# A change to a kernel

A Trainium2 kernel in Tile for eight cores. Each change is traced through the code before it is run; then its result is given, and at the end why.

## The inputs

From the reference program:

~~~python
kernel_name = 'mk_recurrent_d1_jaxref_r4_265dea'
~~~

The reference program's inputs, by name, type and shape, before any split over the cores:

~~~text
L0_attn_x: bfloat16 [8, 512, 256]
L0_attn_W_qkv: bfloat16 [256, 768]
L0_attn_b_qkv: bfloat16 [768]
L0_attn_W_proj: bfloat16 [256, 256]
L0_attn_b_proj: bfloat16 [256]
L0_ffn_gate_w: bfloat16 [7, 256]
L0_ffn_expert_bias: bfloat16 [7]
L0_ffn_sw1: bfloat16 [256, 256]
L0_ffn_sb1: bfloat16 [256]
L0_ffn_sw2: bfloat16 [256, 256]
L0_ffn_sb2: bfloat16 [256]
L0_ffn_rw1: bfloat16 [7, 256, 256]
L0_ffn_rb1: bfloat16 [7, 256]
L0_ffn_rw2: bfloat16 [7, 256, 256]
L0_ffn_rb2: bfloat16 [7, 256]
~~~

## The kernel

This version passes the check below.

~~~python
import concourse.bass as bass
import concourse.tile as tile
from concourse import mybir
from concourse.libnrt import (
    PhysicalAddress,
    get_dma_mask_from_physical,
    logical_to_physical_core_id,
)
from concourse.masks import make_identity
F32 = mybir.dt.float32
BF16 = mybir.dt.bfloat16
AF = mybir.ActivationFunctionType
ALU = mybir.AluOpType
AX = mybir.AxisListType
PSUM = bass.MemoryType.PSUM
DRAM = bass.MemoryType.DRAM
DIAGS = [0, 1, 2, 4, 8, 16, 32, 64, 128, 256]
ND = 10
NEG = -1.0e30
POOL_PRODUCTS = [(0, 0), (0, 1), (1, 9), (1, 0), (1, 1)]
def input_shard_spec():
    return {"L0_attn_x": (("core_a", "core_b", "hbm"), None, None)}
def kernel(tc: tile.TileContext, ins: dict, outs: list) -> None:
    nc = tc.nc
    V, A, P, T, S = nc.vector, nc.scalar, nc.gpsimd, nc.tensor, nc.sync
    x_d = ins["L0_attn_x"]
    wqkv_d, bqkv_d = ins["L0_attn_W_qkv"], ins["L0_attn_b_qkv"]
    wp_d, bp_d = ins["L0_attn_W_proj"], ins["L0_attn_b_proj"]
    gate_d, eb_d = ins["L0_ffn_gate_w"], ins["L0_ffn_expert_bias"]
    sw1_d, sb1_d = ins["L0_ffn_sw1"], ins["L0_ffn_sb1"]
    sw2_d, sb2_d = ins["L0_ffn_sw2"], ins["L0_ffn_sb2"]
    rw1_d, rb1_d = ins["L0_ffn_rw1"], ins["L0_ffn_rb1"]
    rw2_d, rb2_d = ins["L0_ffn_rw2"], ins["L0_ffn_rb2"]
    out_d = outs[0]
    with (
        tc.tile_pool(name="const", bufs=1) as cp,
        tc.tile_pool(name="work", bufs=1) as wp,
        tc.tile_pool(name="rot", bufs=2) as rp,
        tc.tile_pool(name="dram", bufs=1, space=DRAM) as dp,
        tc.tile_pool(name="psg", bufs=3, space=PSUM) as pg,
        tc.tile_pool(name="psh", bufs=3, space=PSUM) as ph,
        tc.tile_pool(name="pso", bufs=2, space=PSUM) as po,
        tc.manual_schedule(
            engines={
                mybir.EngineType.Activation,
                mybir.EngineType.DVE,
                mybir.EngineType.Pool,
                mybir.EngineType.SP,
                mybir.EngineType.PE,
            }
        ),
    ):
        x = wp.tile([128, 4, 256], BF16, name="x")
        xv = x_d[0].rearrange("(b p) c -> p b c", p=128)
        grow = cp.tile([14, 128], BF16, name="grow")
        rows = cp.tile([20, 128], BF16, name="rows")
        wqkv = cp.tile([128, 2, 768], BF16, name="wqkv")
        wqkv_v = wqkv_d.rearrange("(k p) n -> p k n", p=128)
        w1 = cp.tile([128, 16, 256], BF16, name="w1")
        w2 = cp.tile([128, 16, 256], BF16, name="w2")
        wpr = cp.tile([128, 2, 256], BF16, name="wpr")
        bvb = cp.tile([128, 2], BF16, name="bvb")
        rw1v = rw1_d.rearrange("e (k p) h -> p (e k) h", p=128)
        rw2v = rw2_d.rearrange("e (k p) h -> p (e k) h", p=128)
        S.dma_start(out=x[:, 0:2], in_=xv[:, 0:2])
        S.dma_start(out=x[:, 2:4], in_=xv[:, 2:4])
        S.dma_start(out=grow[:], in_=gate_d.rearrange("e (k p) -> (e k) p", p=128))
        S.dma_start(out=wqkv[:, 0], in_=wqkv_v[:, 0])
        S.dma_start(out=wqkv[:, 1], in_=wqkv_v[:, 1])
        S.dma_start(out=rows[0:4], in_=bqkv_d[0:512].rearrange("(r p) -> r p", p=128))
        S.dma_start(out=w1[:, 14:16], in_=sw1_d.rearrange("(k p) h -> p k h", p=128))
        S.dma_start(out=w1[:, 0:6], in_=rw1v[:, 0:6])
        with nc.allow_non_contiguous_dma("256 bias elements"):
            for a in range(2):
                S.dma_start(
                    out=bvb[:, a : a + 1],
                    in_=bqkv_d[512:768].rearrange("(h a d o) -> a d h o", a=2, d=8, o=1)[a],
                )
        for a in range(2):
            S.dma_start(
                out=wpr[:, a], in_=wp_d.rearrange("(h a d) c -> a d h c", a=2, d=8)[a]
            )
        S.dma_start(out=w1[:, 6:14], in_=rw1v[:, 6:14])
        S.dma_start(out=w2[:, 14:16], in_=sw2_d.rearrange("(k p) h -> p k h", p=128))
        S.dma_start(out=w2[:, 0:14], in_=rw2v[:, 0:14])
        b2 = cp.tile([128, 256], BF16, name="b2")
        bp = cp.tile([128, 256], BF16, name="bp")
        ident = cp.tile([128, 128], BF16, name="ident")
        V.memset(ident[:], 0.0)
        P.affine_select(
            out=ident[:],
            in_=ident[:],
            pattern=[[-1, 128]],
            compare_op=ALU.not_equal,
            fill=1.0,
            base=0,
            channel_multiplier=1,
        )
        ident = ident[:]
        ebias = cp.tile([128, 7], BF16, name="ebias")
        P.dma_start(out=ebias[:], in_=eb_d[:].partition_broadcast(128))
        P.dma_start(out=rows[4:18], in_=rb1_d.rearrange("e (k p) -> (e k) p", p=128))
        P.dma_start(out=rows[18:20], in_=sb1_d[:].rearrange("(k p) -> k p", p=128))
        warm = cp.tile([128, 512], BF16, name="warm")
        V.memset(warm[:], 0.0)
        eps = cp.tile([128, 1], F32, name="eps")
        V.memset(eps[:], 1e-5)
        dummy = cp.tile([128, 1], F32, name="dummy")
        A.activation(out=dummy[:], in_=eps[:], func=AF.Sqrt)
        ones = cp.tile([128, 128], BF16, name="ones")
        V.memset(ones[:], 1.0)
        kT = wp.tile([128, 2, 768], BF16, name="kT")
        V.memset(kT[:, :, 0:256], 0.0)
        vs = wp.tile([128, 8, 4, 256], BF16, name="vs")
        V.memset(vs[0:64, 5:8, 0, :], 0.0)
        v_dr = dp.tile([520, 256], BF16, name="v_dr")
        S.dma_start(out=v_dr[0:8], in_=warm[0:8, 0:256])
        V.memset(b2[:], 0.0)
        V.memset(bp[:], 0.0)
        S.dma_start(out=b2[0:7], in_=rb2_d[:, :])
        S.dma_start(out=b2[7:8], in_=sb2_d[:].rearrange("(o c) -> o c", o=1))
        S.dma_start(out=bp[0:1], in_=bp_d[:].rearrange("(o c) -> o c", o=1))
        L = wp.tile([128, 4, 8], F32, name="L")
        comb = wp.tile([128, 4, 8], BF16, name="comb")
        V.memset(L[:], NEG)
        combT = wp.tile([128, 512], BF16, name="combT")
        V.memset(combT[:], 0.0)
        V.memset(comb[:], 1.0)
        warm_ps = ph.tile([128, 512], F32, name="warm_ps", tag="h")
        for _ in range(5):
            T.matmul(warm_ps[:], lhsT=warm[:, 0:128], rhs=warm[:], start=True, stop=True)
        hsel = cp.tile([128, 8], BF16, name="hsel")
        P.memset(hsel[:], 1.0)
        P.affine_select(
            out=hsel[:], in_=hsel[:], pattern=[[-16, 8]], compare_op=ALU.is_ge,
            fill=0.0, base=0, channel_multiplier=1,
        )
        P.affine_select(
            out=hsel[:], in_=hsel[:], pattern=[[16, 8]], compare_op=ALU.is_ge,
            fill=0.0, base=15, channel_multiplier=-1,
        )
        maskn = cp.tile([128, 2, ND, 16], BF16, name="maskn")
        P.memset(maskn[:], 0.0)
        for i, d in enumerate(DIAGS):
            if d == 0:
                continue
            if d >= 128:
                P.memset(maskn[:, 0 : (2 if d == 256 else 1), i], NEG)
            else:
                P.affine_select(
                    out=maskn[:, 0, i],
                    in_=maskn[:, 0, i],
                    pattern=[[0, 16]],
                    compare_op=ALU.is_ge,
                    fill=NEG,
                    base=-d,
                    channel_multiplier=1,
                )
        stats = wp.tile([128, 4, 6], F32, name="stats")
        mv = wp.tile([128, 4, 2], F32, name="mv")
        rstd = wp.tile([128, 4], F32, name="rstd")
        xn = wp.tile([128, 4, 256], BF16, name="xn")
        xT = wp.tile([128, 2, 512], BF16, name="xT")
        xnT = wp.tile([128, 2, 512], BF16, name="xnT")
        cols = cp.tile([128, 20], F32, name="cols")
        gT = cp.tile([128, 7, 2], BF16, name="gT")
        bv = cp.tile([128, 2], F32, name="bv")
        xT_ps = po.tile([128, 2, 512], BF16, name="xT_ps", tag="f")
        for b in range(4):
            for k in range(2):
                T.transpose(
                    xT_ps[:, k, b * 128 : (b + 1) * 128], x[:, b, k * 128 : (k + 1) * 128], ident
                )
        g_ps = po.tile([128, 14], BF16, name="g_ps", tag="f")
        T.transpose(g_ps[:], grow[:], ident[0:14, 0:14])
        T.matmul(warm_ps[:], lhsT=warm[:, 0:128], rhs=warm[:], start=True, stop=True)
        rsd = [slice(0, 2), slice(2, 4)]
        def root(g):
            A.activation(out=rstd[:, rsd[g]], in_=mv[:, rsd[g], 1], func=AF.Sqrt, bias=eps[:])
        def normalize(g):
            V.reciprocal(out=rstd[:, rsd[g]], in_=rstd[:, rsd[g]])
            for b in (2 * g, 2 * g + 1):
                V.tensor_scalar(
                    out=xn[:, b],
                    in0=x[:, b],
                    scalar1=mv[:, b, 0:1],
                    scalar2=rstd[:, b : b + 1],
                    op0=ALU.subtract,
                    op1=ALU.mult,
                )
        def transpose_xn(g):
            xnT_ps = pg.tile([128, 2, 256], BF16, name="xnT_ps", tag="g")
            for b in range(2):
                for k in range(2):
                    T.transpose(
                        xnT_ps[:, k, b * 128 : (b + 1) * 128],
                        xn[:, g * 2 + b, k * 128 : (k + 1) * 128],
                        ident,
                    )
            V.tensor_copy(out=xnT[:, :, g * 256 : (g + 1) * 256], in_=xnT_ps[:])
        V.bn_stats(out=stats[:, 0], in_=x[:, 0])
        V.bn_stats(out=stats[:, 1], in_=x[:, 1])
        V.bn_aggr(out=mv[:, 0], in_=stats[:, 0])
        V.bn_aggr(out=mv[:, 1], in_=stats[:, 1])
        root(0)
        V.bn_stats(out=stats[:, 2], in_=x[:, 2])
        normalize(0)
        V.bn_stats(out=stats[:, 3], in_=x[:, 3])
        V.bn_aggr(out=mv[:, 2], in_=stats[:, 2])
        V.bn_aggr(out=mv[:, 3], in_=stats[:, 3])
        A.copy(out=xT[:, 0], in_=xT_ps[:, 0])
        A.copy(out=gT[:].rearrange("p e k -> p (e k)"), in_=g_ps[:])
        A.copy(out=xT[:, 1], in_=xT_ps[:, 1])
        root(1)
        transpose_xn(0)
        normalize(1)
        lg_ps = po.tile([128, 5, 7], F32, name="lg_ps", tag="f")
        for b in range(4):
            for k in range(2):
                T.matmul(
                    lg_ps[:, b],
                    lhsT=xT[:, k, b * 128 : (b + 1) * 128],
                    rhs=gT[:, :, k],
                    start=k == 0,
                    stop=k == 1,
                )
        for k in range(2):
            T.matmul(lg_ps[:, 4], lhsT=ones[:], rhs=gT[:, :, k], start=k == 0, stop=k == 1)
        lg = wp.tile([128, 5, 7], F32, name="lg")
        r1 = wp.tile([128, 4, 7], F32, name="r1")
        r2 = wp.tile([128, 4, 7], F32, name="r2")
        m8 = wp.tile([128, 4, 8], F32, name="m8")
        th = wp.tile([128, 4], F32, name="th")
        wt = wp.tile([128, 4], F32, name="wt")
        bc47 = lambda ap: ap.unsqueeze(2).to_broadcast([128, 4, 7])
        A.copy(out=lg[:], in_=lg_ps[:])
        A.activation(out=dummy[:], in_=eps[:], func=AF.Gelu)
        P.tensor_tensor(
            out=r1[:],
            in0=lg[:, 4].unsqueeze(1).to_broadcast([128, 4, 7]),
            in1=bc47(mv[:, :, 0]),
            op=ALU.mult,
        )
        P.tensor_tensor(out=r1[:], in0=lg[:, 0:4], in1=r1[:], op=ALU.subtract)
        P.tensor_tensor(out=r1[:], in0=r1[:], in1=bc47(rstd[:]), op=ALU.mult)
        P.tensor_tensor(
            out=L[:, :, 0:7],
            in0=r1[:],
            in1=ebias[:].unsqueeze(1).to_broadcast([128, 4, 7]),
            op=ALU.add,
        )
        qT = wp.tile([128, 2, 512], BF16, name="qT")
        cols_ps = po.tile([128, 20], BF16, name="cols_ps", tag="f")
        T.transpose(cols_ps[:], rows[:], ident[0:20, 0:20])
        def project_v(h):
            ps = ph.tile([128, 2, 256], F32, name="v_ps", tag="h")
            for j in range(2):
                b = h * 2 + j
                for k in range(2):
                    T.matmul(
                        ps[:, j],
                        lhsT=xnT[:, k, b * 128 : (b + 1) * 128],
                        rhs=wqkv[:, k, 512:768],
                        start=k == 0,
                        stop=k == 1,
                    )
            return ps
        def keep_v(h, ps):
            A.copy(
                out=vs[:, 0, h * 2 : h * 2 + 2].rearrange("p j (d h) -> p j d h", h=16),
                in_=ps[:].rearrange("p j (h d) -> p j d h", d=16),
            )
        def project_qk(which, h):
            ps = pg.tile([128, 2, 256], F32, name="qk_ps", tag="g")
            for a in range(2):
                for k in range(2):
                    c0 = which * 256 + a * 128
                    T.matmul(
                        ps[:, a],
                        lhsT=wqkv[:, k, c0 : c0 + 128],
                        rhs=xnT[:, k, h * 256 : (h + 1) * 256],
                        start=k == 0,
                        stop=k == 1,
                    )
            for a in range(2):
                bcol = cols[:, which * 2 + a : 1 + which * 2 + a]
                if which == 0:
                    A.activation(
                        out=qT[:, a, h * 256 : (h + 1) * 256],
                        in_=ps[:, a],
                        func=AF.Identity,
                        bias=bcol,
                    )
                else:
                    V.tensor_scalar(
                        out=kT[:, a, (h + 1) * 256 : (h + 2) * 256],
                        in0=ps[:, a],
                        scalar1=bcol,
                        scalar2=None,
                        op0=ALU.add,
                    )
        v0 = project_v(0)
        V.tensor_copy(out=cols[:], in_=cols_ps[:])
        transpose_xn(1)
        for b in range(4):
            V.max(out=m8[:, b], in_=L[:, b])
        V.tensor_tensor(out=th[:], in0=m8[:, :, 0], in1=m8[:, :, 1], op=ALU.subtract)
        project_qk(0, 0)
        project_qk(1, 0)
        A.activation(out=th[:], in_=th[:], func=AF.Tanh, scale=0.5)
        keep_v(0, v0)
        project_qk(0, 1)
        project_qk(1, 1)
        keep_v(1, project_v(1))
        V.tensor_tensor(out=r1[:], in0=L[:, :, 0:7], in1=bc47(m8[:, :, 0]), op=ALU.is_ge)
        V.tensor_tensor(out=r2[:], in0=L[:, :, 0:7], in1=bc47(m8[:, :, 1]), op=ALU.is_ge)
        V.tensor_scalar(
            out=wt[:], in0=th[:], scalar1=-0.5, scalar2=0.5, op0=ALU.mult, op1=ALU.add
        )
        V.tensor_tensor(out=r1[:], in0=r1[:], in1=bc47(th[:]), op=ALU.mult)
        V.tensor_tensor(out=r2[:], in0=r2[:], in1=bc47(wt[:]), op=ALU.mult)
        V.tensor_copy(out=bv[:], in_=bvb[:])
        V.tensor_tensor(out=comb[:, :, 0:7], in0=r1[:], in1=r2[:], op=ALU.add)
        def shift_v(i):
            d = DIAGS[i]
            if d < 16:
                S.dma_start(
                    out=vs[:, i],
                    in_=v_dr[8 - d : 520 - d].rearrange("(b p) c -> p b c", p=128),
                )
            else:
                S.dma_start(out=vs[d:128, i], in_=vs[0 : 128 - d, 0])
                S.dma_start(out=vs[0:d, i, 1:4], in_=vs[128 - d : 128, 0, 0:3])
        sc = []
        for g in range(2):
            sc_g = pg.tile([128, 2, ND, 16], F32, name="sc", tag="g")
            sc.append(sc_g)
        T.matmul(
            sc[0][:].rearrange("p b d h -> p (b d h)"),
            lhsT=ident,
            rhs=maskn[:].rearrange("p b d h -> p (b d h)"),
            start=True,
            stop=False,
            skip_group_check=True,
        )
        prods = {}
        def product(g, i):
            d = DIAGS[i]
            lo = max(g * 256, d // 128 * 128)
            hi = (g + 1) * 256
            on_pool = (g, i) in POOL_PRODUCTS
            pr = rp.tile([128, 2, 256], BF16, name="pr", tag="prp" if on_pool else "pr", bufs=6)
            (P if on_pool else V).tensor_tensor(
                out=pr[:, :, 0 : hi - lo],
                in0=qT[:, :, lo:hi],
                in1=kT[:, :, 256 + lo - d : 256 + hi - d],
                op=ALU.mult,
            )
            prods[g, i] = pr, lo, hi
        def score(g, i):
            if (g, i) not in prods:
                product(g, i)
            pr, lo, hi = prods[g, i]
            for b in range(lo // 128, hi // 128):
                for a in range(2):
                    T.matmul(
                        sc[g][:, b - g * 2, i, a * 8 : (a + 1) * 8],
                        lhsT=pr[:, a, b * 128 - lo : (b + 1) * 128 - lo],
                        rhs=hsel[:],
                        start=g > 0,
                        stop=True,
                        skip_group_check=True,
                    )
        hT = wp.tile([128, 8, 2, 512], BF16, name="hT")
        bc = wp.tile([128, 7, 512], BF16, name="bc")
        def first_layer(e, j):
            bcol = 18 if e == 7 else 4 + 2 * e
            ps = ph.tile([128, 512], F32, name="h_ps", tag="h")
            for k in range(2):
                T.matmul(
                    ps[:],
                    lhsT=w1[:, 2 * e + k, j * 128 : (j + 1) * 128],
                    rhs=xnT[:, k],
                    start=k == 0,
                    stop=k == 1,
                )
            A.activation(
                out=hT[:, e, j], in_=ps[:], func=AF.Gelu, bias=cols[:, bcol + j : bcol + j + 1]
            )
        def gate(e, engine):
            engine.tensor_tensor(
                out=hT[:, e],
                in0=hT[:, e],
                in1=bc[:, e].unsqueeze(1).to_broadcast([128, 2, 512]),
                op=ALU.mult,
            )
        sxs = []
        def before_exp(g):
            mx = rp.tile([128, 2, 16], F32, name="mx", tag="mx")
            V.tensor_reduce(
                out=mx[:], in_=sc[g][:].rearrange("p b d h -> p b h d"), axis=AX.X, op=ALU.max
            )
            sx = rp.tile([128, 2, ND, 16], F32, name="sx", tag="sx")
            V.tensor_tensor(
                out=sx[:],
                in0=sc[g][:],
                in1=mx[:].unsqueeze(2).to_broadcast([128, 2, ND, 16]),
                op=ALU.subtract,
            )
            sxs.append(sx)
        for i in POOL_PRODUCTS:
            product(*i)
        cT_ps = po.tile([8, 512], BF16, name="cT_ps", tag="f")
        comb_dr = dp.tile([7, 512], BF16, name="comb_dr")
        S.dma_start(out=v_dr[8:520].rearrange("(b p) c -> p b c", p=128), in_=vs[:, 0])
        shift_v(7)
        shift_v(6)
        def load_bc(lo, hi):
            S.dma_start(
                out=bc[:, lo:hi].rearrange("p e t -> p (e t)"),
                in_=comb_dr[lo:hi].rearrange("e t -> (e t)").partition_broadcast(128),
            )
        first_layer(7, 0)
        for b in range(4):
            T.transpose(cT_ps[:, b * 128 : (b + 1) * 128], comb[:, b], ident)
        A.copy(out=combT[0:8], in_=cT_ps[:])
        S.dma_start(out=comb_dr[:], in_=combT[0:7])
        shift_v(5)
        shift_v(1)
        shift_v(2)
        load_bc(0, 2)
        shift_v(3)
        load_bc(2, 4)
        shift_v(4)
        load_bc(4, 7)
        for i in (2, 3, 4, 5, 6, 7, 8):
            product(0, i)
        for i in (2, 3):
            product(1, i)
        score(0, 2)
        score(0, 3)
        score(0, 0)
        first_layer(7, 1)
        score(0, 4)
        score(0, 5)
        score(0, 6)
        first_layer(0, 0)
        score(0, 7)
        score(0, 8)
        score(0, 1)
        before_exp(0)
        first_layer(0, 1)
        for i in (4, 5, 6, 7, 8):
            product(1, i)
        score(1, 2)
        score(1, 3)
        first_layer(1, 0)
        score(1, 9)
        score(1, 4)
        first_layer(1, 1)
        score(1, 5)
        score(1, 6)
        first_layer(2, 0)
        score(1, 7)
        score(1, 8)
        score(1, 0)
        score(1, 1)
        before_exp(1)
        first_layer(2, 1)
        gate(1, P)
        gate(2, P)
        gate(0, V)
        wn = wp.tile([128, 4, ND, 16], BF16, name="wn")
        for g in range(2):
            A.activation(out=sxs[g][:], in_=sxs[g][:], func=AF.Exp, scale=0.25)
        for g in range(2):
            sx = sxs[g]
            sm = rp.tile([128, 2, 16], F32, name="sm", tag="sm")
            V.tensor_reduce(
                out=sm[:], in_=sx[:].rearrange("p b d h -> p b h d"), axis=AX.X, op=ALU.add
            )
            V.reciprocal(out=sm[:], in_=sm[:])
            V.tensor_tensor(
                out=wn[:, g * 2 : g * 2 + 2],
                in0=sx[:],
                in1=sm[:].unsqueeze(2).to_broadcast([128, 2, ND, 16]),
                op=ALU.mult,
            )
        avT = wp.tile([128, 2, 512], BF16, name="avT")
        s_all = []
        tsls = [slice(b * 128, (b + 1) * 128) for b in range(4)]
        def weighted_values(b):
            prod = rp.tile([128, ND, 256], BF16, name="prod", tag="prod", bufs=4)
            wb = lambda i0, i1: (
                wn[:, b, i0:i1].unsqueeze(2).to_broadcast([128, i1 - i0, 16, 16])
            )
            v4 = lambda ap: ap.rearrange("p i (d h) -> p i d h", h=16)
            for i0, i1 in ((0, 4), (4, 8)):
                V.tensor_tensor(
                    out=v4(prod[:, i0:i1]), in0=v4(vs[:, i0:i1, b]), in1=wb(i0, i1), op=ALU.mult
                )
            V.tensor_tensor(out=prod[:, 0:4], in0=prod[:, 0:4], in1=prod[:, 4:8], op=ALU.add)
            terms = [0, 1, 2, 3]
            for i, back in ((8, 1), (9, 2)):
                if b >= back:
                    terms.append(i)
                    V.tensor_tensor(
                        out=v4(prod[:, i : i + 1]),
                        in0=v4(vs[:, 0:1, b - back]),
                        in1=wb(i, i + 1),
                        op=ALU.mult,
                    )
            prods[b] = prod, terms
        def sum_values(b):
            prod, terms = prods[b]
            ps = pg.tile([128, 2, 128], F32, name="av_ps", tag="g")
            for a in range(2):
                for i in terms:
                    T.matmul(
                        ps[:, a],
                        lhsT=prod[:, i, a * 128 : (a + 1) * 128],
                        rhs=ident,
                        start=i == 0,
                        stop=i == terms[-1],
                    )
            for a in range(2):
                A.activation(
                    out=avT[:, a, tsls[b]], in_=ps[:, a], func=AF.Identity, bias=bv[:, a : a + 1]
                )
        def project_out(b):
            s_ps = (pg if b == 3 else ph).tile(
                [128, 256], F32, name="s_ps", tag="g" if b == 3 else "h"
            )
            for a in range(2):
                T.matmul(
                    s_ps[:], lhsT=avT[:, a, tsls[b]], rhs=wpr[:, a], start=a == 0, stop=False
                )
            T.matmul(s_ps[:], lhsT=ones[:], rhs=bp[:], start=False, stop=True)
            s_all.append(s_ps)
        o = wp.tile([128, 4, 256], BF16, name="o")
        every = wp.tile([128, 4, 8, 256], BF16, name="every")
        f_all = []
        def open_second(h):
            f_ps = po.tile([128, 2, 256], F32, name="f_ps", tag="f")
            f_all.append(f_ps)
            for j in range(2):
                T.matmul(
                    f_ps[:, j],
                    lhsT=combT[:, tsls[h + 2 * j]],
                    rhs=b2[:],
                    start=j == 0,
                    stop=False,
                    skip_group_check=True,
                )
        def second_layer(experts, blocks):
            for e in experts:
                for b in blocks:
                    for j in range(2):
                        T.matmul(
                            f_all[b % 2][:, b // 2],
                            lhsT=hT[:, e, j, tsls[b]],
                            rhs=w2[:, 2 * e + j],
                            start=False,
                            stop=e == 6 and j == 1,
                            skip_group_check=True,
                        )
        def finish_block(b):
            gl = rp.tile([128, 256], F32, name="gl", tag="gl")
            A.activation(out=gl[:], in_=f_all[b % 2][:, b // 2], func=AF.Silu)
            V.tensor_tensor(out=gl[:], in0=s_all[b][:], in1=gl[:], op=ALU.mult)
            V.tensor_tensor(out=o[:, b], in0=gl[:], in1=x[:, b], op=ALU.add)
        every_block = range(4)
        open_second(0)
        open_second(1)
        second_layer((7,), every_block)
        first_layer(3, 0)
        first_layer(3, 1)
        first_layer(4, 0)
        second_layer((0,), every_block)
        first_layer(4, 1)
        second_layer((1,), (0, 1))
        first_layer(5, 0)
        second_layer((1,), (2, 3))
        first_layer(5, 1)
        weighted_values(0)
        gate(3, P)
        gate(4, P)
        sum_values(0)
        first_layer(6, 0)
        second_layer((2,), every_block)
        first_layer(6, 1)
        A.activation(out=dummy[:], in_=eps[:], func=AF.Silu)
        project_out(0)
        weighted_values(1)
        sum_values(1)
        gate(5, V)
        gate(6, V)
        second_layer((3,), every_block)
        project_out(1)
        weighted_values(2)
        weighted_values(3)
        second_layer((4, 5, 6), (0,))
        finish_block(0)
        second_layer((4, 5, 6), (1,))
        finish_block(1)
        sum_values(2)
        second_layer((4, 5, 6), (2,))
        project_out(2)
        finish_block(2)
        sum_values(3)
        second_layer((4, 5, 6), (3,))
        project_out(3)
        finish_block(3)
        out_v = out_d.rearrange("r (b p) c -> b p r c", p=128)
        with tc.collective(
            replica_groups=[list(range(8))], shared_outs=[every[:]], sems=4
        ) as cc:
            for arm in tc.SwitchCoreId([mybir.EngineType.Pool, mybir.EngineType.SP], n=128):
                rank = arm.logical % 8
                lead = logical_to_physical_core_id(
                    arm.logical - rank, arm.node_id_4, trn_type="TRN2"
                )
                pa = PhysicalAddress.from_phys(lead)
                if rank == 0:
                    cc.wait_entry_barrier(synchronizes=[every[:]])
                for b in range(4):
                    if rank:
                        cc.remote_dma(
                            every[:, b, rank],
                            o[:, b],
                            remote_sem=cc.sems[b],
                            pid=pa.pnc,
                            routing_id=pa.rid,
                            dma_engine_mask=get_dma_mask_from_physical(arm.pa.phys, lead),
                        )
                    else:
                        total = 0
                        for r in range(1, 8):
                            src = logical_to_physical_core_id(
                                arm.logical + r, arm.node_id_4, trn_type="TRN2"
                            )
                            total += get_dma_mask_from_physical(src, lead).bit_count()
                        S.dma_start(out=out_v[b, :, 0], in_=o[:, b])
                        cc.wait_inc(cc.sems[b], total, acquire=[every[:, b]])
                        S.dma_start(out=out_v[b, :, 1:8], in_=every[:, b, 1:8])
~~~

## The check

Each version is built for the chip and then run in the instruction-level simulator with its race detector on. The run must end, and the outputs must be finite and agree with the reference within bounds. A version can fail by a data race, a semaphore race, a deadlock, NaN or inf, wrong values, a read of memory that it has not written, or a refusal by the build. The simulator fills memory that was never written with NaN and refuses most reads of bytes that still belong to an earlier tile. Tile gives a tile its slot at its first write; tiles of one tag take their slots in the order in which the code first writes them, while other ready work may be reordered; a deadlock over slots is found when the kernel is built.

## Change 1, to the kernel above

~~~diff
--- before.py
+++ after.py
@@ -67,9 +67,15 @@
         S.dma_start(out=grow[:], in_=gate_d.rearrange("e (k p) -> (e k) p", p=128))
         S.dma_start(out=wqkv[:, 0], in_=wqkv_v[:, 0])
         S.dma_start(out=wqkv[:, 1], in_=wqkv_v[:, 1])
+        v_dr = dp.tile([520, 256], BF16, name="v_dr")
+        warm = cp.tile([128, 512], BF16, name="warm")
+        V.memset(warm[:], 0.0)
+        S.dma_start(out=v_dr[0:8], in_=warm[0:8, 0:256])
         S.dma_start(out=rows[0:4], in_=bqkv_d[0:512].rearrange("(r p) -> r p", p=128))
         S.dma_start(out=w1[:, 14:16], in_=sw1_d.rearrange("(k p) h -> p k h", p=128))
         S.dma_start(out=w1[:, 0:6], in_=rw1v[:, 0:6])
+        S.dma_start(out=w1[:, 6:14], in_=rw1v[:, 6:14])
+        S.dma_start(out=w2[:, 14:16], in_=sw2_d.rearrange("(k p) h -> p k h", p=128))
         with nc.allow_non_contiguous_dma("256 bias elements"):
             for a in range(2):
                 S.dma_start(
@@ -80,8 +86,6 @@
             S.dma_start(
                 out=wpr[:, a], in_=wp_d.rearrange("(h a d) c -> a d h c", a=2, d=8)[a]
             )
-        S.dma_start(out=w1[:, 6:14], in_=rw1v[:, 6:14])
-        S.dma_start(out=w2[:, 14:16], in_=sw2_d.rearrange("(k p) h -> p k h", p=128))
         S.dma_start(out=w2[:, 0:14], in_=rw2v[:, 0:14])
         b2 = cp.tile([128, 256], BF16, name="b2")
         bp = cp.tile([128, 256], BF16, name="bp")
@@ -101,8 +105,6 @@
         P.dma_start(out=ebias[:], in_=eb_d[:].partition_broadcast(128))
         P.dma_start(out=rows[4:18], in_=rb1_d.rearrange("e (k p) -> (e k) p", p=128))
         P.dma_start(out=rows[18:20], in_=sb1_d[:].rearrange("(k p) -> k p", p=128))
-        warm = cp.tile([128, 512], BF16, name="warm")
-        V.memset(warm[:], 0.0)
         eps = cp.tile([128, 1], F32, name="eps")
         V.memset(eps[:], 1e-5)
         dummy = cp.tile([128, 1], F32, name="dummy")
@@ -113,13 +115,8 @@
         V.memset(kT[:, :, 0:256], 0.0)
         vs = wp.tile([128, 8, 4, 256], BF16, name="vs")
         V.memset(vs[0:64, 5:8, 0, :], 0.0)
-        v_dr = dp.tile([520, 256], BF16, name="v_dr")
-        S.dma_start(out=v_dr[0:8], in_=warm[0:8, 0:256])
         V.memset(b2[:], 0.0)
         V.memset(bp[:], 0.0)
-        S.dma_start(out=b2[0:7], in_=rb2_d[:, :])
-        S.dma_start(out=b2[7:8], in_=sb2_d[:].rearrange("(o c) -> o c", o=1))
-        S.dma_start(out=bp[0:1], in_=bp_d[:].rearrange("(o c) -> o c", o=1))
         L = wp.tile([128, 4, 8], F32, name="L")
         comb = wp.tile([128, 4, 8], BF16, name="comb")
         V.memset(L[:], NEG)
@@ -249,6 +246,9 @@
             in1=ebias[:].unsqueeze(1).to_broadcast([128, 4, 7]),
             op=ALU.add,
         )
+        P.dma_start(out=b2[0:7], in_=rb2_d[:, :])
+        P.dma_start(out=b2[7:8], in_=sb2_d[:].rearrange("(o c) -> o c", o=1))
+        P.dma_start(out=bp[0:1], in_=bp_d[:].rearrange("(o c) -> o c", o=1))
         qT = wp.tile([128, 2, 512], BF16, name="qT")
         cols_ps = po.tile([128, 20], BF16, name="cols_ps", tag="f")
         T.transpose(cols_ps[:], rows[:], ident[0:20, 0:20])
@@ -421,6 +421,7 @@
                 in_=comb_dr[lo:hi].rearrange("e t -> (e t)").partition_broadcast(128),
             )
         first_layer(7, 0)
+        first_layer(7, 1)
         for b in range(4):
             T.transpose(cT_ps[:, b * 128 : (b + 1) * 128], comb[:, b], ident)
         A.copy(out=combT[0:8], in_=cT_ps[:])
@@ -440,7 +441,6 @@
         score(0, 2)
         score(0, 3)
         score(0, 0)
-        first_layer(7, 1)
         score(0, 4)
         score(0, 5)
         score(0, 6)
@@ -460,11 +460,11 @@
         first_layer(1, 1)
         score(1, 5)
         score(1, 6)
+        score(1, 0)
+        score(1, 1)
         first_layer(2, 0)
         score(1, 7)
         score(1, 8)
-        score(1, 0)
-        score(1, 1)
         before_exp(1)
         first_layer(2, 1)
         gate(1, P)
@@ -577,35 +577,37 @@
         first_layer(3, 1)
         first_layer(4, 0)
         second_layer((0,), every_block)
-        first_layer(4, 1)
-        second_layer((1,), (0, 1))
-        first_layer(5, 0)
-        second_layer((1,), (2, 3))
-        first_layer(5, 1)
         weighted_values(0)
         gate(3, P)
         gate(4, P)
+        first_layer(4, 1)
+        second_layer((1,), (0,))
+        first_layer(5, 0)
+        second_layer((1,), (1,))
+        first_layer(5, 1)
+        second_layer((1,), (2,))
+        gate(5, P)
+        first_layer(6, 0)
+        second_layer((1,), (3,))
         sum_values(0)
-        first_layer(6, 0)
-        second_layer((2,), every_block)
         first_layer(6, 1)
         A.activation(out=dummy[:], in_=eps[:], func=AF.Silu)
+        second_layer((2,), every_block)
         project_out(0)
         weighted_values(1)
+        gate(6, V)
         sum_values(1)
-        gate(5, V)
-        gate(6, V)
         second_layer((3,), every_block)
         project_out(1)
         weighted_values(2)
-        weighted_values(3)
         second_layer((4, 5, 6), (0,))
         finish_block(0)
+        sum_values(2)
         second_layer((4, 5, 6), (1,))
+        project_out(2)
+        weighted_values(3)
         finish_block(1)
-        sum_values(2)
         second_layer((4, 5, 6), (2,))
-        project_out(2)
         finish_block(2)
         sum_values(3)
         second_layer((4, 5, 6), (3,))
~~~

### Trace

1. Hunks in order.
 - Load hunk: `v_dr`, `warm`, its memset and the store to `v_dr[0:8]` move up among the S loads. `w1[:, 6:14]` and `w2[:, 14:16]` now load before `bvb` and `wpr`. The old sites of all of these are removed.
 - Bias hunk: the loads of `b2[0:7]`, `b2[7:8]` and `bp[0:1]` leave S and go to P, after the four Pool `tensor_tensor` that build `L`.
 - `first_layer(7, 1)` moves ahead of the `cT_ps` transposes (tag "h", one PSUM bank).
 - `score(1, 0)` and `score(1, 1)` move ahead of `first_layer(2, 0)` (bank of `sc[1]`).
 - Tail hunk: `weighted_values`, `gate`, `first_layer`, `second_layer`, `sum_values` and `project_out` are re-interleaved. It touches `hT`, `bc`, `prod`, tags "g" and "h", and `f_all`. `gate(5, …)` moves from V to P.

2. `warm` and `v_dr`. `V.memset(warm[:], 0.0)` is now the first V instruction, and the store `S.dma_start(out=v_dr[0:8], in_=warm[0:8, 0:256])` reads it afterwards in the trace, so Tile supplies the wait. Does that store stall S for ever? The memset depends on nothing, so S resumes. Later readers of `warm` are the warm-up matmuls, which still follow the memset. `v_dr[8:520]` is disjoint from rows 0 to 7, and `shift_v(1)` reads `v_dr[7:519]`, which needs both writes; both are traced before it. The name `v_dr` is defined once.

3. Bias loads on P. `b2` and `bp` are zeroed by V before the DMAs are traced, so the write order memset then DMA is kept by a tracked dependency. All are BF16 (inputs and tiles), a plain copy, and the Trainium skill's DMA page lets GpSimd issue such copies through the software generator. First readers are `open_second(0)` for `b2` and `project_out(0)` for `bp`, both traced far later. The neighbours on P are the `L` add before and the `hsel`-era work already done, then the Pool products; none of these waits on `b2`. Legal and ordered.

4. `first_layer(7, 1)` earlier. Tag "h" has 3 slots, first written in the order `warm_ps`, `v_ps`, `v_ps`, then `h_ps` for (7,0) and (7,1). The fourth tile needs `warm_ps` released, whose last use is a PE matmul before `lg_ps`. The fifth needs the first `v_ps`, released by `keep_v(0, v0)` on A, which precedes both Gelu instructions on A. `w1[:, 14:16]` and `cols` are written earlier. No cycle.

5. `score(1, 0)`, `score(1, 1)` earlier. They read Pool products 4 and 5 of tag "prp", which has `bufs=6`, so no slot is reused. For tag "pr" the V products count 7 for g=0, then (1,2) and (1,3) as 8 and 9, then (1,4) to (1,8) as 10 to 14. The 14th needs the 8th, (1,2), released by `score(1, 2)`, which PE runs earlier than the moved scores. In `sc[1]` each matmul has `start=g > 0`, thus True, and `stop=True`. By the PSUM page of the Trainium skill a starting matmul clears bits and not data, and every group here is a single matmul over its own 8 columns, so order among them does not alter the sums. `before_exp(1)` still follows all ten diagonals 0 to 9.

6. Tail, PSUM slots. Tag "h": all `first_layer` calls end with (6,1), placed before `project_out(0)`; then `s_ps` 0, 1, 2 occupy three slots held to `finish_block`, with no later "h" request. Tag "g": after `sc` is consumed come `av_ps` 0 to 3 and `s_ps` 3, each `av_ps` drained by A. `sum_values(2)` now follows `finish_block(0)`; its V work, `weighted_values(2)`, is issued before `finish_block(0)`'s V work. `weighted_values(3)` comes after `project_out(2)` and before `finish_block(1)`, and needs only `wn` and `vs`. `prod` has `bufs=4` for four blocks. No wait cycle appears.

7. Tail, the gates against the layers that fill `hT`. `first_layer(e, j)` writes `out=hT[:, e, j]`, one j at a time. `gate(e, engine)` has `in0=hT[:, e]` with the shape `[128, 2, 512]`, so it reads both j. Each gate therefore needs (e,0) and (e,1) before it.
 - e=0, 1, 2: (0,1), (1,1), (2,1) precede `gate(1, P)`, `gate(2, P)`, `gate(0, V)`. Closed.
 - e=3: `first_layer(3, 0)` and `first_layer(3, 1)` precede `gate(3, P)`. Closed.
 - e=5: (5,0) and (5,1) precede `gate(5, P)`. Closed.
 - e=6: (6,0) and (6,1) precede `gate(6, V)`. Closed.
 - e=4: the new order is `first_layer(4, 0)`, `second_layer((0,), every_block)`, `weighted_values(0)`, `gate(3, P)`, `gate(4, P)`, `first_layer(4, 1)`. The gate stands ahead of the second half.

8. Does anything else write `hT[:, 4, 1]` before `gate(4, P)`? `hT = wp.tile([128, 8, 2, 512], BF16, name="hT")` is one tile with `bufs=1` and no memset; its writers are the Gelu of `first_layer` and the gates. Gates 0 to 3 write their own e only. So 512 elements per partition at (4,1) are unwritten when the gate reads them.

9. Could the schedule rescue it by running the Gelu first? Tile derives dependencies from the traced order. The gate traced first makes the Gelu of (4,1) a write after the gate's read and write of the same bytes, so A waits for Pool. The order is fixed, and the unwritten read is certain.

10. What follows it, if the read were tolerated: the gate multiplies the NaN fill and writes NaN to `hT[:, 4, 1]`. Then `first_layer(4, 1)` overwrites that half with a finite Gelu that never receives `bc[:, 4]`. `second_layer((4, 5, 6), …)` then uses an ungated half for expert 4. Even if the read were tolerated, the outputs would carry a wrong term for every token whose weight for expert 4 is not 1.

11. The collective section is untouched: `cc.sems[b]`, `o` and `every` keep their uses.

12. Weighing: one fault, met on every schedule. The first event is `gate(4, P)` reading never-written bytes of `hT[:, 4, 1]`; the NaN on the way and the ungated half would be its consequences if the read were tolerated. No race or deadlock was found ahead of it. The forecast is a failure by a read of memory not yet written.

Verdict before the run: it reads memory that it has not written, or goes out of bounds (chance of passing: 2 in 100).

### Result

The version read memory that it had not written, or went out of bounds.

~~~text
concourse.bass_interp.WorkerFailure: Worker process crashed during simulation: 1 (exit code 1), 2 (exit code 1), 3 (exit code 1), 4 (exit code 1), 5 (exit code 1), 6 (exit code 1), 7 (exit code 1), 8 (exit code 1)
Worker 1 raised RuntimeError: Attempt to read data for sbuf tensor hT_345 (id: 45) accessed memory that's partially uninitialized
(The other workers' errors are in this exception's `raised`, and on stderr.)
~~~

## Trying a fix

Step 7 found this fault and step 8 its extent. The message's `hT_345` is the tile `hT`, and the uninitialized part is `hT[:, 4, 1]`, read by `gate(4, P)`. A repair has to fill that half first, so the gate moves behind `first_layer(4, 1)`; the other gates already follow both halves.

~~~diff
--- before.py
+++ after.py
@@ -580,6 +580,6 @@
         weighted_values(0)
         gate(3, P)
+        first_layer(4, 1)
         gate(4, P)
-        first_layer(4, 1)
         second_layer((1,), (0,))
         first_layer(5, 0)
~~~

Both Gelu writes for expert 4 now precede `gate(4, P)`, and `second_layer((4, 5, 6), (0,))` still comes later, so it reads gated values. Pool waits for one more Gelu, whose matmuls wait on `gate(0, V)` but on no later Pool work, so no cycle arises. The PSUM request order is unchanged. The remaining risk is a fault in the re-interleaved tail or the moved loads that the crash hid; none shows in the code. Chance of passing: 92 in 100.

The patched version passed the check.

The pass confirms that expert 4's gate now reads two written halves, and that no second fault stood behind the first in the simulator; the patched version was not run on a chip. The patch cures the fault with one swap of neighbouring lines and keeps the rest of the change. It gives up only the place of `gate(4, P)` directly behind `gate(3, P)`.

## Why change 1 failed

The deciding rule is that dependencies follow the traced order: a write traced after a read of the same bytes waits for that read and never feeds it. In the passing kernel `first_layer(4, 1)` stood ahead of `gate(4, P)`, and that alone protected the gate.

A chip would be harmed too (not run): the Gelu would overwrite the half after the gate and leave it without its factor `bc[:, 4]`.

The trace in hindsight. The forecast was right. Step 7 decided it by comparing what `gate` reads with what each `first_layer` call writes; steps 8 and 9 closed the two ways out, another writer and a favourable reordering. The product counts in step 5 hold: with `bufs=6` the 14th reuses the 8th's slot. The patched version keeps every other line of the change, so its pass settles the doubts of steps 2 to 6 for the simulator.

To carry over. When calls are re-interleaved and one helper fills a tile in parts while another reads it whole, list every part's writer before each whole-tile read, including the reads that stayed in place while a writer moved; Tile follows the traced order and will not move a later write ahead of the read.
